# A change to a kernel

A Trainium2 kernel in raw Bass. Each change is traced through the code before it is run; then its result is given, and at the end why.

## The inputs

From the reference program:

~~~python
kernel_name = 'mk_adj_resnorm_d2_adj_r2_546a28'
_drawn_inputs = setup_inputs
def setup_inputs(seed: int=0):
    np.random.seed(seed)
    _w = jnp.asarray
    def _rec_inputs():
        import jax
        import jax.numpy as jnp
        _gk = jax.random.key(seed)
        x = -0.0004776 + 1.001 * jax.random.normal(jax.random.fold_in(_gk, 1), (1354, 512), jnp.float32)
        _a = jax.random.bernoulli(jax.random.fold_in(_gk, 2), 0.00295421, (1354, 1354))
        _a = jnp.logical_or(_a, jnp.eye(1354, dtype=bool))
        _af = _a.astype(jnp.float32)
        adj = _af
        return (x, adj)
    x, adj = _rec_inputs()
    def _L0_gnn_setup():
        import jax, jax.numpy as jnp
        import numpy as np
        N, H, E, HEADS = (1500, 512, 10000, 8)
        DK = H // HEADS
        key = jax.random.key(seed)
        k1, k2, k3, k4 = jax.random.split(key, 4)
        inst_feature = jax.random.normal(k1, (N, H), dtype=jnp.float32)
        rel_pair_index = jax.random.randint(k2, (E, 2), 0, N, dtype=jnp.int64)
        agg = jnp.zeros((N, N), dtype=jnp.float32)
        agg = agg.at[rel_pair_index[:, 0], rel_pair_index[:, 1]].set(1.0)
        agg = agg.at[jnp.arange(N), jnp.arange(N)].set(1.0)
        std = float(np.sqrt(2.0 / (H + DK)))
        Wq = jax.random.normal(k3, (H, H), dtype=jnp.float32) * std
        Wk = jax.random.normal(k4, (H, H), dtype=jnp.float32) * std
        bq = jnp.zeros((H,), dtype=jnp.float32)
        bk = jnp.zeros((H,), dtype=jnp.float32)
        return {'inst_feature': inst_feature, 'aggregator_matrix': agg, 'rel_pair_index': rel_pair_index, 'Wq': Wq, 'bq': bq, 'Wk': Wk, 'bk': bk}
    _L0_gnn_all = _L0_gnn_setup()
    _L0_gnn_in = {k: v for k, v in _L0_gnn_all.items() if k in ('rel_pair_index', 'Wq', 'bq', 'Wk', 'bk')}
    del _L0_gnn_all
    def _L1_gnn_setup():
        import jax, jax.numpy as jnp
        import numpy as np
        N = 4096
        IN_FEATURES = 512
        OUT_FEATURES = 512
        key = jax.random.key(seed)
        k_x, k_adj, k_w, k_b = jax.random.split(key, 4)
        x = jax.random.normal(k_x, (N, IN_FEATURES), dtype=jnp.float32)
        adj = jax.random.uniform(k_adj, (N, N), dtype=jnp.float32)
        stdv = 1.0 / np.sqrt(OUT_FEATURES)
        weight = jax.random.uniform(k_w, (IN_FEATURES, OUT_FEATURES), dtype=jnp.float32, minval=-stdv, maxval=stdv)
        bias = jax.random.uniform(k_b, (OUT_FEATURES,), dtype=jnp.float32, minval=-stdv, maxval=stdv)
        return {'x': x, 'adj': adj, 'weight': weight, 'bias': bias}
    _L1_gnn_all = _L1_gnn_setup()
    _L1_gnn_in = {k: v for k, v in _L1_gnn_all.items() if k in ('weight', 'bias')}
    del _L1_gnn_all
    return {'x': x, 'adj': adj, 'L0_gnn_rel_pair_index': _L0_gnn_in['rel_pair_index'], 'L0_gnn_Wq': _L0_gnn_in['Wq'], 'L0_gnn_bq': _L0_gnn_in['bq'], 'L0_gnn_Wk': _L0_gnn_in['Wk'], 'L0_gnn_bk': _L0_gnn_in['bk'], 'L1_gnn_weight': _L1_gnn_in['weight'], 'L1_gnn_bias': _L1_gnn_in['bias']}
def setup_inputs(seed=0):
    import zlib
    import numpy as np
    out = dict(_drawn_inputs(seed))
    spreads = {'L0_gnn_bq': (0.0, 2.0), 'L0_gnn_bk': (0.0, 2.0)}
    factors = {'L0_gnn_Wq': 40.394, 'L0_gnn_Wk': 46.139, 'L1_gnn_bias': 3.95}
    for name, (base, spread) in spreads.items():
        noise = np.random.default_rng([zlib.crc32(name.encode()), seed]).standard_normal(out[name].shape)
        drawn = base * np.exp(spread * noise) if base else spread * noise
        out[name] = jnp.asarray(drawn.astype(out[name].dtype))
    for name, factor in factors.items():
        out[name] = (out[name] * factor).astype(out[name].dtype)
    return out
~~~

## The kernel

This version passes the check below. Parts that the changes do not touch are left out, as marked.

~~~python
import numpy as np
import concourse.bass as bass
from concourse import mybir
from contextlib import ExitStack
N = 1354
H = 512
E = 10000
HEADS = 8
DK = H // HEADS
P = 128
T = (N + P - 1) // P
LAST = N - (T - 1) * P
NP = T * P
KF = H // P
EP = P
EC = -(-E // EP)
SLOTS = 64
TOP = 8
LOOKED = 47
LEFT = EC - LOOKED
EB = 4
WP = P // 2
WORD_ONE = 2.0 ** -6
LOOKS = (LEFT + EB - 1) // EB
HOT_PARTS = 3
FIRST_PARTS = ((0, 3), (3, 6), (6, 9), (9, T))
WORDS_BEFORE = {2: (2,), 3: (3,), 4: (4,), 5: (5, 6), 6: (7, 8), 7: (9, 10)}
CASTS_AFTER = {0: (4,), 1: (5,), 2: (6,), 3: (7, 8), 4: (9,), 5: (10,)}
LOOKS_IN = {8: (0, 1, 2, 3), 9: (4, 5, 6, 7)}
# ... lines 30 to 33 left out
SPANS = [(0, 512), (512, 1024), (1024, N)]
UNITS = KF * len(SPANS)
# ... lines 36 to 43 left out
WS = 256.0
WQS = 16.0
# ... lines 46 to 48 left out
FAR = 4096.0
GONE = -1e30
def resnorm_graph(nc, x, adj, pairs, pairs_left, b_qk, w1, b1, adj_t, adj_cols, wq_t, wk_t, adj_diag, out):
    f32, f16, i32 = mybir.dt.float32, mybir.dt.float16, mybir.dt.int32
# ... lines 53 to 55 left out
    with ExitStack() as ctx:
        def sb(name, shape, dt=f32):
            return ctx.enter_context(nc.sbuf_tensor(name, shape, dt))
        def sem(name):
# ... lines 60 to 76 left out
        wT = sb("wT", [P, 2, KF, H])
# ... lines 78 to 87 left out
        stackL = sb("stackL", [P, NP], f16)
# ... lines 89 to 94 left out
        ident = sb("ident", [P, P])
        ones = sb("ones", [P, P])
        ones16 = sb("ones16", [P, P], f16)
# ... lines 98 to 100 left out
        earlier = sb("earlier", [P, SLOTS])
        col_no = sb("col_no", [P, NP], f16)
# ... lines 103 to 127 left out
        wqk_hi = [a[:, 0:KF * H].rearrange("p (k o) -> p k o", k=KF)
                  for a in (cols[:, :].bitcast(f16), y[:, :, :].rearrange("p a h -> p (a h)").bitcast(f16))]
        wqk_lo = [hot[:, n * KF * H:(n + 1) * KF * H].rearrange("p (k o) -> p k o", k=KF) for n in range(2)]
        top_key = sb("top_key", [P, 2 * TOP])
        top_i = sb("top_i", [P, 4, TOP], i32)
        found = sb("found", [P, TOP])
        top3 = sb("top3", [P, TOP, 3], f16)
        flag = sb("flag", [P, TOP], f16)
        many = sb("many", [P, 1])
        some = sb("some", [P, 1])
        many16 = sb("many16", [P, 1], f16)
        seen = sb("seen", [P, TOP])
        total = sb("total", [P, 1])
        pos = sb("pos", [P, 3, TOP])
        pos16 = sb("pos16", [P, TOP], f16)
        pos_all = ed_cand[0:EP]
        slot = sb("slot", [P, 16])
# ... lines 145 to 148 left out
        def take(n):
            nonlocal at
            at += n
# ... lines 152 to 157 stand in the diff
        xsT, xoT = (a.bitcast(f16).rearrange("p (a n) -> p a n", a=2) for a in (xsT, xoT))
        qk = take(KF * P).rearrange("p (k two g) -> p k two g", k=KF, two=2)
        score = take(HEADS * EXTRA).rearrange("p (h g) -> p h g", h=HEADS)
        assert at <= 3 * KF * H
        bias_row = raw[0:1, 3 * KF * H - 2 * H:3 * KF * H - H]
        bias_hl = raw[0:1, 3 * KF * H - H:3 * KF * H].bitcast(f16).rearrange("p (a h) -> p a h", a=2)
        dT = onehot[:, 0:2 * KF * SLOTS].rearrange("p (a n) -> p a n", a=2)
        mix = xs[:, :, :, :].rearrange("p a t h -> p (a t h)").rearrange("p (a k i) -> p a k i", a=2, k=KF)
        d_adj, d_live, d_mask, d_score = (raw[:, n * N:(n + 1) * N] for n in range(4))
        d_x = raw[:, 4 * N:4 * N + H]
        d_prob, d_share = flat_stage[:, 0:N], flat_stage[:, N:2 * N]
        d_shareT = flat_stage[:, 2 * N:2 * N + NP].rearrange("p (k i) -> p k i", k=T)
# ... lines 170 to 173 left out
        d_no = sb("d_no", [P, 1])
        d_st = sb("d_st", [P, 12])
        d_s = sb("d_s", [P, 24])
# ... lines 177 to 183 stand in the diff
        diag_loaded, counts_stored, idx_ready, edges_looked_up = map(sem, ("diag_loaded", "counts_stored", "idx_ready", "edges_looked_up"))
        row_stored, col_stored, row_spread, col_spread = map(sem, ("row_stored", "col_stored", "row_spread", "col_spread"))
        y_stored = [sem(f"y_stored{i}") for i in range(YS)]
        pad_zeroed, consts, slot_consts, late_consts, bit_eye_ready = map(sem, ("pad_zeroed", "consts", "slot_consts", "late_consts", "bit_eye_ready"))
        dve_step, pool_step, edges_split = map(sem, ("dve_step", "pool_step", "edges_split"))
        x_hi, x_lo, w1_hi, w1_lo = map(sem, ("x_hi", "x_lo", "w1_hi", "w1_lo"))
        first_cast, adj_cast, words_done, words_folded, table_ready = map(sem, ("first_cast", "adj_cast", "words_done", "words_folded", "table_ready"))
        first_loaded = [sem(f"first_loaded{i}") for i in range(len(FIRST_PARTS))]
        hot_ready, looked, picked, selected = map(sem, ("hot_ready", "looked", "picked", "selected"))
        sums_done, coefs_ready = map(sem, ("sums_done", "coefs_ready"))
# ... lines 194 to 200 stand in the diff
        xsub_T, xobj_T, xsT_ready, xoT_ready, q_done, k_done = map(sem, ("xsub_T", "xobj_T", "xsT_ready", "xoT_ready", "q_done", "k_done"))
        xsT_hi, xoT_hi, wqk_hi_ready, wqk_lo_ready = map(sem, ("xsT_hi", "xoT_hi", "wqk_hi_ready", "wqk_lo_ready"))
        cols_in, cols_laid, scores_ready, scores_spread = map(sem, ("cols_in", "cols_laid", "scores_ready", "scores_spread"))
        live_done, exps_in, exps_done, shares_ready, mixed = map(sem, ("live_done", "exps_in", "exps_done", "shares_ready", "mixed"))
        qk_read, change_ready, change_T, dT_hi, dT_lo = map(sem, ("qk_read", "change_ready", "change_T", "dT_hi", "dT_lo"))
        dS_done, right_hi, right_lo, low_ready = map(sem, ("dS_done", "right_hi", "right_lo", "low_ready"))
        bias_row_loaded, bias_split, biased, ones_laid, out_done, z_ready, z_moments, z_root = map(sem, ("bias_row_loaded", "bias_split", "biased", "ones_laid", "out_done", "z_ready", "z_moments", "z_root"))
        z_stats, z_normed, z_half_normed = map(sem, ("z_stats", "z_normed", "z_half_normed"))
        map_clear, map_idx_ready, map_zeroed, map_marked = map(sem, ("map_clear", "map_idx_ready", "map_zeroed", "map_marked"))
        general_in, rows_in, general_step, early_read = map(sem, ("general_in", "rows_in", "general_step", "early_read"))
        turn = sem("turn")
        out_stored = [sem(f"out_stored{i}") for i in range(4)]
        last_stored = [sem(f"last_stored{i}") for i in range(2)]
# ... lines 214 to 227 left out
        def overflow(eng):
            eng.wait_ge(count_ready, 1)
            return eng.If(eng.value_load(count_i[0:1, 0:1], min_val=0, max_val=E) > SLOTS)
        def general_sp(sp):
# ... lines 232 to 238 left out
            sp.wait_ge(map_marked, 16 * EC)
# ... lines 240 to 244 left out
        def general_pool(pool):
            pool.wait_ge(map_idx_ready, 1)
            pool.wait_ge(map_zeroed, 16 * T)
            for c in range(EC):
                nc.gpsimd.indirect_dma_start(
                    out=live_flat, out_offset=bass.IndirectOffsetOnAxis(ap=ed_idx[0:EP, c:c + 1], axis=0),
                    in_=ones[0:EP, 0:1], in_offset=None, bounds_check=N * N - 1, oob_is_err=False).then_inc(map_marked, 16)
                pool.wait_ge(map_marked, 16 * (c + 1))
            pool.wait_ge(turn, FINISHED)
        def general_pe(pe):
            mm = nc.tensor.matmul
# ... lines 256 to 304 left out
        def general_act(act):
# ... lines 306 to 314 left out
            with act.Fori(0, T) as t:
# ... lines 316 to 332 left out
                A.activation(d_st[:, 10:11], d_st[:, 7:8], ACT.Sqrt, bias=eps[:]).then_inc(turn, 1)
                act.wait_ge(turn, at + TAIL + 7)
                A.activation(d_x1, d_y, ACT.Identity, bias=d_st[:, 9:10], scale=d_st[:, 8:9]).then_inc(turn, 1)
            act.wait_ge(turn, FINISHED)
        def general_dve(dve):
# ... lines 338 to 341 left out
            def step(ins):
                nonlocal k
                k += 1
                ins.then_inc(general_step, 1)
                dve.wait_ge(general_step, base + k)
# ... lines 347 to 421 left out
            V.memset(mix[:, :, :, N:NP], 0.0).then_inc(turn, 1)
            with dve.Fori(0, KF) as f:
# ... lines 424 to 427 left out
                for b, (i, j) in enumerate(SPANS):
# ... lines 429 to 431 left out
                    last = V.scalar_tensor_tensor(low, acc[b][:, 0:j - i], 1.0 / XS, high, ALU.mult, ALU.subtract)
# ... lines 433 to 447 left out
        def _(sp):
# ... lines 449 to 457 left out
            sp.dma_start(x_sb[64:LAST, T - 1, :], x[(T - 1) * P + 64:N, :]).then_inc(x_loaded[3], 16)
# ... lines 459 to 479 left out
            sp.dma_start(bias_row[:, :], b1.rearrange("(o h) -> o h", o=1)).then_inc(bias_row_loaded, 16)
# ... lines 481 to 483 left out
            sp.dma_start(wT[:, 0], wq_t.rearrange("(k p) o -> p k o", p=P)).then_inc(wq_loaded, 16)
            sp.dma_start(wT[:, 1], wk_t.rearrange("(k p) o -> p k o", p=P)).then_inc(wk_loaded, 16)
            sp.wait_ge(bias_split, 2)
            sp.dma_start(stackR[BIAS_ROW:BIAS_ROW + 1, :, :], bias_hl[:, :, :]).then_inc(biased, 16)
# ... lines 488 to 500 left out
        def _(pool):
# ... lines 502 to 504 left out
            nc.gpsimd.memset(ones16[:], 1.0).then_inc(pool_step, 1)
            nc.gpsimd.memset(ones[:], 1.0).then_inc(pool_step, 1)
            nc.gpsimd.memset(ident[:], 0.0).then_inc(pool_step, 1)
# ... lines 508 to 516 left out
            nc.gpsimd.affine_select(out=ident[:], in_=ident[:], compare_op=ALU.not_equal, fill=1.0,
                                    base=0, pattern=[[-1, P]], channel_multiplier=1).then_inc(slot_consts, 1)
            nc.gpsimd.affine_select(out=below16[:], in_=ones16[:], compare_op=ALU.is_gt, fill=0.0,
# ... lines 520 to 522 left out
            nc.gpsimd.memset(earlier[:], 1.0).then_inc(late_consts, 1)
            for half in range(2):
                pool.wait_ge(late_consts, 1 + half)
                part = earlier[64 * half:64 * half + 64, :]
                nc.gpsimd.affine_select(out=part, in_=part, compare_op=ALU.is_gt, fill=0.0,
                                        base=0, pattern=[[-1, SLOTS]], channel_multiplier=1).then_inc(late_consts, 1)
            pool.wait_ge(late_consts, 3)
            nc.gpsimd.iota(col_no[:], pattern=[[1, NP]], base=0, channel_multiplier=0,
                           allow_small_or_imprecise_dtypes=True).then_inc(late_consts, 1)
            pool.wait_ge(idx_ready, 1)
            for c in range(LOOKED):
                nc.gpsimd.indirect_dma_start(
                    out=ed_adj[0:EP, c:c + 1], out_offset=None, in_=adj_flat,
                    in_offset=bass.IndirectOffsetOnAxis(ap=ed_idx[0:EP, c:c + 1], axis=0)).then_inc(edges_looked_up, 16)
            pool.wait_ge(top_ready, 1)
            for c in range(TOP):
# ... lines 539 to 547 stand in the diff
                in_offset=bass.IndirectOffsetOnAxis(ap=slot_i[:, 1:2], axis=0)).then_inc(xobj_in, 16)
            nc.gpsimd.indirect_dma_start(
                out=xsub, out_offset=None, in_=x,
# ... lines 551 to 561 left out
            pool.wait_ge(ones_laid, 1)
            for rows_in in (cols_in, xsub_in, xobj_in, gsub_in):
                pool.wait_ge(rows_in, 16)
            nc.gpsimd.tensor_copy(stackL[0:BIAS_ROW, 0:N], col_rows).then_inc(cols_laid, 1)
# ... lines 566 to 569 left out
        def _(act):
# ... lines 571 to 579 left out
            def root(s, floor):
                return nc.scalar.activation(s[:, 10:11], s[:, 7:8], ACT.Sqrt, bias=floor)
            def high_x(g):
                act.wait_ge(x_loaded[g], 16 if g < 3 else 48)
                for t in range(*FIRST_PARTS[g]):
                    nc.scalar.mul(xs[:, 0, t, :], x_sb[:, t, :], XS).then_inc(x_hi, 1)
# ... lines 586 to 590 left out
            for k in range(T):
                nc.scalar.mul(bit_eye[:, k, 0:WP], fold_eye[:], WORD_ONE * 2 ** k).then_inc(bit_eye_ready, 1)
# ... lines 593 to 597 left out
            for i in range(T):
                act.wait_ge(moments_ready, i + 1)
                act.wait_ge(coefs_ready, i + 1)
                root(st[:, i % 2], eps_row[:, i:i + 1]).then_inc(root_ready, 1)
                act.dma_start(sums_dram[i * P:(i + 1) * P, 0:H], y4(i)).then_inc(y_stored[i % YS], 16)
                for t in CASTS_AFTER.get(i, ()):
# ... lines 604 to 609 stand in the diff
                act.wait_ge(x1_ready, i + 1)
                nc.scalar.mul(x1s[:, 0, i, :], x_sb[:, i, :], XS).then_inc(x1_hi, 1)
            def mix_high(u):
# ... lines 613 to 621 stand in the diff
            nc.scalar.mul(wqk_hi[1], wT[:, 1], WQS).then_inc(wqk_hi_ready, 1)
            act.wait_ge(bias_row_loaded, 16)
            nc.scalar.mul(bias_hl[:, 0], bias_row[:, :], WS).then_inc(bias_split, 1)
            for u in range(3):
# ... lines 626 to 633 stand in the diff
            nc.scalar.mul(xsT[:, 0], tr[1][:, 0:KF * SLOTS], XS).then_inc(xsT_hi, 1)
            act.wait_ge(k_done, 1)
            act.wait_ge(bias_loaded, 16)
            for k in range(KF):
                last = nc.scalar.activation(kT_slots[:, k * SLOTS:(k + 1) * SLOTS], tr[2][:, k * SLOTS:(k + 1) * SLOTS],
# ... lines 639 to 663 stand in the diff
            for t in range(T):
                act.wait_ge(z_moments, t + 1)
                root(st[:, t % 2], eps[:]).then_inc(z_root, 1)
                act.wait_ge(z_stats, t + 1)
                part = y4(t) if t < T - 1 else y4(t)[:, 0:HALF]
                nc.scalar.activation(part, part, ACT.Identity, bias=st[:, t % 2, 9:10],
                                     scale=st[:, t % 2, 8:9]).then_inc(z_normed, 1)
# ... lines 671 to 674 left out
        def _(dve):
            steps = 0
            def step(ins):
                nonlocal steps
                steps += 1
                ins.then_inc(dve_step, 1)
                dve.wait_ge(dve_step, steps)
# ... lines 682 to 714 left out
            def split_x(t):
                dve.wait_ge(x_hi, t + 1)
                V.scalar_tensor_tensor(xs[:, 1, t, :], x_sb[:, t, :], XS, xs[:, 0, t, :],
                                       ALU.mult, ALU.subtract).then_inc(x_lo, 1)
# ... lines 719 to 728 left out
            def coefs(ts):
                dve.wait_ge(dve_step, steps)
                col = slice(ts[0], ts[-1] + 1)
                step(V.scalar_tensor_tensor(gain[:, col], counts[:, col, 0], XS, two_c0[:, col], ALU.mult, ALU.add))
                step(V.reciprocal(gain[:, col], gain[:, col]))
                step(V.tensor_tensor(inv[:, col], gain[:, col], neg_c0[:, col], ALU.mult))
                step(V.tensor_scalar(inv[:, col], inv[:, col], 1.0, None, ALU.add))
                V.scalar_tensor_tensor(eps_row[:, col], inv[:, col], EPS, inv[:, col], ALU.mult, ALU.mult).then_inc(coefs_ready, len(ts))
# ... lines 737 to 742 left out
            def hot_part(n):
                a, b = LEFT * EP * n // HOT_PARTS, LEFT * EP * (n + 1) // HOT_PARTS
                dve.wait_ge(row_spread, 16)
                V.tensor_scalar(hot[:, a:b], hot[:, a:b], row_no[:, 0:1], None, ALU.is_equal).then_inc(hot_ready, 1)
            def pick(n):
                dve.wait_ge(looked, n + 1)
                dve.wait_ge(col_spread, 16)
                part, bank = edge_slice(n), tr[n % 2]
                V.scalar_tensor_tensor(hot[:, part], cols[:, part], row_no[:, 0:1], bank[:, 0:part.stop - part.start],
                                       ALU.is_equal, ALU.mult).then_inc(picked, 1)
            def mix_low(u):
                i, j = SPANS[u // KF]
                dve.wait_ge(mix_hi, u + 1)
                V.scalar_tensor_tensor(mix[:, 1, u % KF, i:j], mix_bank(u)[:, 0:j - i], 1.0 / XS, mix[:, 0, u % KF, i:j],
                                       ALU.mult, ALU.subtract).then_inc(mix_lo, 1)
# ... lines 758 to 771 left out
            def add_sums(i):
                dve.wait_ge(sums_done, i + 1)
                dve.wait_ge(coefs_ready, i + 1)
                if i >= YS:
                    dve.wait_ge(x1_ready, i - YS + 1)
                    dve.wait_ge(y_stored[i % YS], 16 * (i // YS))
                V.scalar_tensor_tensor(y4(i), sum_bank(i)[:, :], gain[:, i:i + 1], x_sb[:, i, :],
                                       ALU.mult, ALU.add).then_inc(y_ready, 1)
                dve.wait_ge(y_ready, i + 1)
                if i >= 2:
                    dve.wait_ge(x1_ready, i - 1)
                moments(st[:, i % 2], y4(i)).then_inc(moments_ready, 1)
# ... lines 784 to 786 left out
            def low_x1(i):
                dve.wait_ge(x1_hi, i + 1)
                V.scalar_tensor_tensor(x1s[:, 1, i, :], x_sb[:, i, :], XS, x1s[:, 0, i, :],
                                       ALU.mult, ALU.subtract).then_inc(x1_lo, 1)
# ... lines 791 to 794 left out
            def left_candidates():
# ... lines 796 to 804 left out
                V.tensor_scalar(ti[:, 3], pos[0:EP, 0], -1.0, 0.0, ALU.add, ALU.max).then_inc(top_ready, 1)
            def left_over():
                step(V.scalar_tensor_tensor(ed_junk[0:EP, LOOKED:EC], left_cand, 0.0, ones[0:EP, 0:LEFT], ALU.is_gt, ALU.mult, accum_out=many[0:EP]))
                step(V.tensor_scalar(many[0:EP], many[0:EP], float(TOP), FAR, ALU.is_gt, ALU.mult))
            def top_candidates():
                nonlocal steps
                dve.wait_ge(edges_looked_up, 16 * LOOKED)
                V.scalar_tensor_tensor(cand[:, 0:LOOKED], ed_adj[0:EP], 1.0, ekey[:, 0:LOOKED], ALU.is_equal, ALU.mult).then_inc(dve_step, 1)
                steps += 1
                dve.wait_ge(top_found, 16 * TOP)
                step(V.scalar_tensor_tensor(cand[:, LOOKED:LOOKED + TOP], got, 1.0, left_key, ALU.is_equal, ALU.mult))
                step(V.max(best, cand[:, 0:LOOKED + TOP]))
                V.tensor_scalar(flag[0:EP], best, 0.0, None, ALU.is_gt).then_inc(flags_ready, 1)
# ... lines 818 to 823 left out
                steps += 3
            def many_candidates():
                step(V.scalar_tensor_tensor(ed_junk[0:EP, 0:LOOKED + TOP], cand[:, 0:LOOKED + TOP], 0.0, ones[0:EP, 0:LOOKED + TOP],
# ... lines 827 to 836 stand in the diff
                    dve.wait_ge(dve_step, steps)
                    V.tensor_scalar(fold_in[:, 0, :], folded[:], 2 ** T - 1, None, ALU.bitwise_and).then_inc(dve_step, 1)
                    V.tensor_scalar(fold_in[:, 1, :], folded[:], T, None, ALU.logical_shift_right).then_inc(dve_step, 1)
# ... lines 840 to 873 stand in the diff
            dve.wait_ge(numbered, 1)
            tot = acc[3][:, TOT:TOT + TOP]
            step(V.tensor_tensor_scan(seen[:], ones[:, 0:TOP], tot, 0.0, ALU.mult, ALU.add))
            step(V.tensor_tensor(pos[:, 0], seen[:], tot, ALU.subtract))
            step(V.tensor_tensor(pos[:, 1], pos[:, 0], acc[3][:, PRE:PRE + TOP], ALU.add))
            step(V.tensor_tensor(pos16[0:EP], pos[0:EP, 1], pos[0:EP, 2], ALU.add))
            V.tensor_tensor(onehot[0:EP].rearrange("p (f c) -> p f c", f=P), pos16[0:EP].unsqueeze(1).broadcast_to([EP, P, TOP]),
                            slot_no[0:EP], ALU.is_equal).then_inc(onehot_ready, 1)
            many_candidates()
# ... lines 883 to 907 stand in the diff
            step(V.tensor_tensor_reduce(out=junk, in0=same[:, 0:SLOTS], in1=earlier[:], scale=1.0, scalar=0.0,
                                        op0=ALU.mult, op1=ALU.max, accum_out=dup_row))
            step(V.tensor_tensor_reduce(out=junk, in0=keq, in1=earlier[:], scale=1.0, scalar=0.0,
                                        op0=ALU.mult, op1=ALU.max, accum_out=dup_key))
# ... lines 912 to 919 stand in the diff
            V.scalar_tensor_tensor(xsT[:, 1], tr[1][:, 0:KF * SLOTS], XS, xsT[:, 0], ALU.mult, ALU.subtract).then_inc(xsT_ready, 1)
            dve.wait_ge(w1_hi, 1)
            V.scalar_tensor_tensor(whl[:, 1], w1_raw, WS, whl[:, 0], ALU.mult, ALU.subtract).then_inc(w1_lo, 1)
# ... lines 923 to 925 left out
            for k in range(KF):
                last = V.scalar_tensor_tensor(qk[:, k], tr[1][:, k * SLOTS:(k + 1) * SLOTS].unsqueeze(1).broadcast_to([P, 2, SLOTS]),
                                              bias_q[:, k:k + 1],
# ... lines 929 to 935 stand in the diff
            dve.wait_ge(dots_done, 1)
            step(V.tensor_scalar(sc, tr[2][:, 0:HEADS], 1.0 / (XS * WQS * np.sqrt(DK)), keep, ALU.mult, ALU.mult))
            step(V.tensor_scalar(sc, sc, gone, None, ALU.add))
            V.tensor_tensor(spread[0:64].rearrange("p (h g) -> p h g", h=HEADS), eye.unsqueeze(1).broadcast_to([64, HEADS, SLOTS]),
                            sc[0:64].unsqueeze(2).broadcast_to([64, HEADS, SLOTS]), ALU.mult).then_inc(scores_ready, 1)
            step(V.tensor_scalar(keq, same[:, 0:SLOTS], -1.0, -GONE, ALU.add, ALU.mult))
# ... lines 942 to 945 left out
            dve.wait_ge(scores_spread, 1)
            step(V.tensor_tensor(score[:, :, 0:SLOTS], tr[1][:, :].rearrange("p (h g) -> p h g", h=HEADS),
                                 keq.unsqueeze(1).broadcast_to([P, HEADS, SLOTS]), ALU.add))
# ... lines 949 to 955 stand in the diff
            plain, off = slot[:, 7:8], slot[:, 9:10]
            step(V.tensor_tensor(off, gsub[:, H:H + 1], aii, ALU.subtract))
            step(V.tensor_tensor(plain, off, tr[2][:, HEADS:HEADS + 1], ALU.subtract))
# ... lines 959 to 980 left out
            step(V.tensor_tensor(vv, cdw[:, 2:3], cdw[:, 0:1], ALU.subtract))
            step(V.tensor_tensor(vv, vv, keep, ALU.mult))
            V.tensor_scalar(vsame[0:64], same[0:64], vv[0:64], None, ALU.mult).then_inc(shares_ready, 1)
            n = small[:, 64:68]
            step(V.tensor_tensor(n[:, 0:1], cdw[:, 0:1], aii, ALU.mult))
            step(V.scalar_tensor_tensor(n[:, 1:2], cdw[:, 1:2], 1.0, n[:, 0:1], ALU.add, ALU.subtract))
            step(V.tensor_scalar(n[:, 2:3], both, cdw[:, 0:1], 1.0 / A0, ALU.mult, ALU.mult))
# ... lines 988 to 998 stand in the diff
            dve.wait_ge(slot_root, 2)
            step(scale_shift(norm_b))
# ... lines 1001 to 1008 stand in the diff
            V.scalar_tensor_tensor(stackR[64:P, 1, :], dx1[64:P, :], WS, stackR[64:P, 0, :], ALU.mult, ALU.subtract).then_inc(right_lo, 1)
# ... lines 1010 to 1015 stand in the diff
            def finish_stats(t):
                dve.wait_ge(z_root, t + 1)
                scale_shift(st[:, t % 2]).then_inc(z_stats, 1)
            for t in range(T - 1):
# ... lines 1020 to 1022 left out
                V.scalar_tensor_tensor(y4(t), out_bank(t)[:, :], 1.0 / WS, x_sb[:, OUT_ORDER[t], :], ALU.mult, ALU.add).then_inc(z_ready, 1)
# ... lines 1024 to 1031 left out
            for n, (a, b) in enumerate(LAST_PARTS):
                part = y4(t)[:, a:b]
                dve.wait_ge(out_done, T + n)
                V.scalar_tensor_tensor(part, last_bank(n)[:, 0:b - a], 1.0 / WS, x_sb[:, OUT_ORDER[t], a:b],
# ... lines 1036 to 1050 left out
        def _(pe):
            mm = nc.tensor.matmul
# ... lines 1053 to 1071 left out
            def look(n):
# ... lines 1073 to 1077 left out
                if n >= 2:
                    pe.wait_ge(picked, n - 1)
                mm(tr[n % 2][:, 0:part.stop - part.start], table[:], hot[:, part], start=True, stop=True).then_inc(looked, 1)
# ... lines 1081 to 1083 left out
            for g, (a, b) in enumerate(FIRST_PARTS):
                ks = range(a, b)
# ... lines 1086 to 1096 left out
            def select(n):
                pe.wait_ge(picked, n + 1)
# ... lines 1099 to 1102 left out
            for i in range(2, T):
# ... lines 1104 to 1107 left out
                looks = LOOKS_IN.get(i, ())
                for n, (a, b) in enumerate(zip(LOOK_AT, LOOK_AT[1:] + (T,))):
                    if looks:
                        look(looks[n])
                    sum_neighbours(i, range(a, b), range(2))
                    if i == T - 1 and n == 0:
                        for c in range(LOOKS):
                            select(c)
            def mix_rows(first, last):
                for u, k in MIX_ORDER[first:last]:
                    i, j = SPANS[u // KF]
                    f = u % KF
                    if k == 0 and 2 <= u < 4:
                        pe.wait_ge(y_ready, T - 3 + u)
                    elif k == 0 and u >= 4:
                        pe.wait_ge(mix_lo, u - 3)
                    if u == 0:
                        pe.wait_ge(x1_lo, k + 1)
                    for half in range(2):
                        ins = mm(mix_bank(u)[:, 0:j - i], x1s[0:width[k], half, k, f * P:(f + 1) * P], adjT[0:width[k], k, i:j],
# ... lines 1128 to 1158 stand in the diff
                    for k in range(KF):
                        for m, (w, a) in enumerate(((hi, 0), (hi, 1), (lo, 0))):
                            last = mm(bank[:, o * SLOTS:(o + 1) * SLOTS], w[:, k, o * P:(o + 1) * P],
# ... lines 1162 to 1189 stand in the diff
                for n, (a, b) in enumerate(((0, 0), (0, 1), (1, 0))):
# ... lines 1191 to 1197 stand in the diff
                    for m, (a, b) in enumerate(((0, 0), (0, 1), (1, 0))):
                        last = mm(bank, mix[:, a, k, t * P:(t + 1) * P], whl[:, b, k, columns], start=(k == 0 and m == 0), stop=False)
                return last
# ... lines 1201 to 1203 left out
            with overflow(pe):
                for n in range(EARLY):
                    mm(out_bank(n)[:, :], ones16[:], whl[:, 0, 0, :], start=False, stop=True)
# ... lines 1207 to 1209 left out
            def correct(bank, n, columns):
# ... lines 1211 to 1217 left out
                for half in range(2):
                    last = mm(bank, stackL[:, t * P:(t + 1) * P], stackR[:, half, columns], start=False, stop=(half == 1))
# ... lines 1220 to 1267 left out
~~~

## The check

Each version is built for the chip and then run in the instruction-level simulator with its race detector on. The run must end, and the outputs must be finite and agree with the reference within bounds. A version can fail by a data race, a semaphore race, a deadlock, NaN or inf, wrong values, a read of memory that it has not written, or a refusal by the build. The simulator fills memory that was never written with NaN and refuses most reads of bytes that still belong to an earlier tile.

## Change 1, to the kernel above

~~~diff
--- before.py
+++ after.py
@@ -152,6 +152,7 @@
             return raw[:, at - n:at]
         EXTRA = SLOTS + 3
         xsub, xobj, spread, same, keq, vsame, small = map(take, (H, H, H, P, SLOTS, P, 80))
+        subs16 = spread.bitcast(f16)
         head_of = take(2)
         gsub, q, kk, dx1 = map(take, (GW, H, H, H))
         xsT, xoT, kT_slots = (take(KF * SLOTS) for _ in range(3))
@@ -177,7 +178,7 @@
         tr = [ctx.enter_context(nc.psum_tensor(f"tr{i}", [P, 512], f32)) for i in range(3)]
         tr16 = [b[:, :].bitcast(f16) for b in tr]
         acc = [ctx.enter_context(nc.psum_tensor(f"acc{i}", [P, 512], f32)) for i in range(5)]
-        WORD, PRE, TOT, MANY, CMP = 0, EC, EC + TOP, EC + 2 * TOP, EC + 2 * TOP + 4
+        WORD, PRE, TOT, CMP = 0, EC, EC + TOP, EC + 2 * TOP + 4
         edges_loaded, left_loaded, w1_loaded, wq_loaded, wk_loaded, bias_loaded = map(sem, ("edges_loaded", "left_loaded", "w1_loaded", "wq_loaded", "wk_loaded", "bias_loaded"))
         x_loaded = [sem(f"x_loaded{i}") for i in range(4)]
         adj_loaded = [sem(f"adj_loaded{i}") for i in range(RING)]
@@ -194,7 +195,7 @@
         y_ready, stats_ready, x1_ready, x1_hi, x1_lo = map(sem, ("y_ready", "stats_ready", "x1_ready", "x1_hi", "x1_lo"))
         mix_done, mix_hi, mix_lo, keys_ready, dots_done = map(sem, ("mix_done", "mix_hi", "mix_lo", "keys_ready", "dots_done"))
         moments_ready, root_ready, slot_moments, slot_root = map(sem, ("moments_ready", "root_ready", "slot_moments", "slot_root"))
-        top_ready, top_found, flags_ready, numbered, many_ready, onehot_ready, compacted = map(sem, ("top_ready", "top_found", "flags_ready", "numbered", "many_ready", "onehot_ready", "compacted"))
+        top_ready, top_found, flags_ready, numbered, many_ready, many_counted, onehot_ready, compacted = map(sem, ("top_ready", "top_found", "flags_ready", "numbered", "many_ready", "many_counted", "onehot_ready", "compacted"))
         count_ready = sem("count_ready")
         slot_idx_ready, xsub_in, xobj_in, gsub_in = map(sem, ("slot_idx_ready", "xsub_in", "xobj_in", "gsub_in"))
         spread_ready, subs_spread, same_ready = map(sem, ("spread_ready", "subs_spread", "same_ready"))
@@ -539,9 +540,6 @@
                 nc.gpsimd.indirect_dma_start(
                     out=found[0:EP, c:c + 1], out_offset=None, in_=adj_flat,
                     in_offset=bass.IndirectOffsetOnAxis(ap=top_i[0:EP, 3, c:c + 1], axis=0)).then_inc(top_found, 16)
-            pool.wait_ge(edges_looked_up, 16 * LOOKED)
-            pool.wait_ge(top_found, 16 * TOP)
-            nc.gpsimd.memset(stackL[0:64, :], 1.0).then_inc(ones_laid, 1)
             pool.wait_ge(slot_idx_ready, 1)
             nc.gpsimd.indirect_dma_start(
                 out=xobj, out_offset=None, in_=x,
@@ -604,6 +602,10 @@
                     cast_adj(t)
                 if i == T - 1:
                     act.dma_start(sums_dram.rearrange("(t p) c -> p t c", p=P)[:, :, H:GW], counts[:, :, :]).then_inc(counts_stored, 16)
+                if i == T - 2:
+                    act.wait_ge(picked, LOOKS)
+                    act.wait_ge(wq_loaded, 16)
+                    nc.scalar.mul(wqk_hi[0], wT[:, 0], WQS).then_inc(wqk_hi_ready, 1)
                 act.wait_ge(stats_ready, i + 1)
                 nc.scalar.activation(x_sb[:, i, :], y4(i), ACT.Identity, bias=st[:, i % 2, 9:10],
                                      scale=st[:, i % 2, 8:9]).then_inc(x1_ready, 1)
@@ -613,9 +615,6 @@
                 i, j = SPANS[u // KF]
                 act.wait_ge(mix_done, u + 1)
                 nc.scalar.mul(mix[:, 0, u % KF, i:j], mix_bank(u)[:, 0:j - i], 1.0 / XS).then_inc(mix_hi, 1)
-            act.wait_ge(picked, LOOKS)
-            act.wait_ge(wq_loaded, 16)
-            nc.scalar.mul(wqk_hi[0], wT[:, 0], WQS).then_inc(wqk_hi_ready, 1)
             for b in range(2):
                 act.wait_ge(y_stored[b], 16 * len(range(b, T, YS)))
             act.wait_ge(wk_loaded, 16)
@@ -626,8 +625,9 @@
                 mix_high(u)
             act.wait_ge(w1_loaded, 16)
             nc.scalar.mul(whl[:, 0], w1_raw, WS).then_inc(w1_hi, 1)
-            for u in range(3, 5):
-                mix_high(u)
+            act.wait_ge(late_consts, 4)
+            nc.scalar.activation(stackL[0:64, :], col_no[0:64, :], ACT.Identity, bias=ones[0:64, 0:1], scale=0.0).then_inc(ones_laid, 1)
+            mix_high(3)
             act.wait_ge(xobj_T, 1)
             nc.scalar.mul(xoT[:, 0], tr[2][:, 0:KF * SLOTS], XS).then_inc(xoT_hi, 1)
             act.wait_ge(xsub_T, 1)
@@ -639,25 +639,26 @@
                                             ACT.Identity, bias=bias_col[:, 1, k:k + 1], scale=1.0 / (XS * WQS))
             last.then_inc(keys_ready, 1)
             nc.scalar.activation(table_loader[:, 1:2], eps[:], ACT.Exp)
+            mix_high(4)
             mix_high(5)
-            mix_high(6)
             act.wait_ge(exps_in, 1)
             nc.scalar.activation(score, score, ACT.Exp).then_inc(exps_done, 1)
             nc.scalar.activation(table_loader[:, 2:3], eps[:], ACT.Sqrt)
             act.wait_ge(slot_moments, 1)
             root(st[:, 0], eps[:]).then_inc(slot_root, 1)
+            mix_high(6)
             mix_high(7)
-            mix_high(8)
             act.wait_ge(slot_moments, 2)
             root(st[:, 1], eps[:]).then_inc(slot_root, 1)
+            mix_high(8)
             mix_high(9)
-            mix_high(10)
             act.wait_ge(change_T, 1)
             nc.scalar.mul(dT[:, 0, :], tr[0][:, 0:KF * SLOTS], XS).then_inc(dT_hi, 1)
             act.wait_ge(change_ready, 1)
             nc.scalar.mul(stackR[64:P, 0, :], dx1[64:P, :], WS).then_inc(right_hi, 1)
             act.wait_ge(dS_done, 1)
             nc.scalar.mul(stackR[0:BIAS_ROW, 0, :], tr[2][0:BIAS_ROW, :], 1.0 / XS).then_inc(right_hi, 1)
+            mix_high(10)
             mix_high(11)
             with overflow(act):
                 general_act(act)
@@ -827,10 +828,14 @@
                                             ALU.is_gt, ALU.mult, accum_out=some[0:EP]))
                 V.tensor_scalar(many16[0:EP], some[0:EP], many[0:EP], float(TOP), ALU.add, ALU.is_gt).then_inc(many_ready, 1)
             for i in range(T):
-                if i == T - 1:
-                    low_x1(T - 2)
+                looks = LOOKS_IN.get(i + 1, ())
+                for n in looks[:1]:
+                    pick(n)
+                if i == T - 2:
+                    coefs(WORDS_BEFORE[7])
+                add_sums(i)
+                if i == T - 2:
                     left_candidates()
-                add_sums(i)
                 for t in WORDS_BEFORE.get(i + 1, ()):
                     fold(t)
                 if i == 6:
@@ -840,34 +845,37 @@
                     steps += 2
                     dve.wait_ge(dve_step, steps)
                     V.tensor_copy(table[:], fold_in[:, :, :].rearrange("p a w -> p (a w)")).then_inc(table_ready, 1)
-                if i + 1 in WORDS_BEFORE:
+                if i + 1 in WORDS_BEFORE and i != 6:
                     coefs(WORDS_BEFORE[i + 1])
-                looks = LOOKS_IN.get(i + 1, ())
-                for n in looks[:1]:
+                for n in looks[1:2]:
                     pick(n)
+                if i == T - 1:
+                    low_x1(T - 2)
                 scale_shift_of(i)
-                for n in looks[1:2]:
+                for n in looks[2:3]:
                     pick(n)
                 if 1 <= i < T - 1:
                     low_x1(i - 1)
-                for n in looks[2:]:
+                for n in looks[3:]:
                     pick(n)
                 if 4 <= i < 4 + HOT_PARTS:
                     hot_part(i - 4)
+            def low_weights(n, ks):
+                dve.wait_ge(wqk_hi_ready, n + 1)
+                for k in ks:
+                    V.scalar_tensor_tensor(wqk_lo[n][:, k], wT[:, n, k], WQS, wqk_hi[n][:, k], ALU.mult, ALU.subtract).then_inc(wqk_lo_ready, 1)
+            left_over()
+            V.memset(mix[:, :, :, N:NP], 0.0)
+            low_weights(0, range(0, 2))
             low_x1(T - 1)
-            V.memset(mix[:, :, :, N:NP], 0.0)
-            left_over()
-            for n in range(2):
-                dve.wait_ge(wqk_hi_ready, n + 1)
-                V.scalar_tensor_tensor(wqk_lo[n], wT[:, n], WQS, wqk_hi[n], ALU.mult, ALU.subtract).then_inc(wqk_lo_ready, 1)
-                mix_low(n)
+            low_weights(0, range(2, KF))
+            low_weights(1, range(KF))
             dve.wait_ge(slot_consts, 3)
             step(V.tensor_copy(slot_no[:, :, :], slot_of[:, :].unsqueeze(2).broadcast_to([P, P, TOP])))
             dve.wait_ge(bias_loaded, 16)
             step(V.tensor_scalar(bias_q[:, :], bias_col[:, 0, :], XS * WQS, None, ALU.mult))
-            mix_low(2)
-            dve.wait_ge(bias_split, 1)
-            V.scalar_tensor_tensor(bias_hl[:, 1], bias_row[:, :], WS, bias_hl[:, 0], ALU.mult, ALU.subtract).then_inc(bias_split, 1)
+            for u in range(2):
+                mix_low(u)
             top_candidates()
             dve.wait_ge(flags_ready, 1)
             step(V.tensor_scalar(pos[0:EP, 2], flag[0:EP], -FAR, FAR, ALU.mult, ALU.add))
@@ -883,25 +891,25 @@
             dve.wait_ge(compacted, 1)
             step(V.tensor_copy(slot[:, 0:3], acc[3][:, CMP:CMP + 3]))
             V.tensor_copy(slot_i[:], slot[:, 0:2]).then_inc(slot_idx_ready, 1)
-            step(V.scalar_tensor_tensor(total[:], acc[3][:, MANY:MANY + 1], 2.0 * SLOTS, seen[:, TOP - 1:TOP], ALU.mult, ALU.add))
+            sub, col, valid = slot[:, 3:4], slot[:, 1:2], slot[:, 2:3]
+            step(V.tensor_scalar(slot[:, 5:6], valid, -1.0, FAR, ALU.add, ALU.mult))
+            step(V.tensor_tensor(sub, slot[:, 0:1], slot[:, 5:6], ALU.add))
+            eye = ident[0:64, 0:64]
+            step(V.tensor_scalar(subs16[0:64, 0:64], eye, sub[0:64], None, ALU.mult))
+            step(V.tensor_scalar(subs16[0:64, 64:128], eye, sub[0:64], None, ALU.mult))
+            V.tensor_scalar(subs16[0:64, 128:192], eye, col[0:64], None, ALU.mult).then_inc(spread_ready, 1)
+            dve.wait_ge(many_counted, 1)
+            step(V.scalar_tensor_tensor(total[:], tr[1][:, 0:1], 2.0 * SLOTS, seen[:, TOP - 1:TOP], ALU.mult, ALU.add))
             V.tensor_scalar(count_i[:], total[:], float(E), None, ALU.min).then_inc(count_ready, 1)
             step(V.tensor_scalar(fits, total[:], float(SLOTS), None, ALU.is_le))
-            sub, key, valid = slot[:, 3:4], slot[:, 4:5], slot[:, 2:3]
-            step(V.tensor_scalar(slot[:, 5:6], valid, -1.0, FAR, ALU.add, ALU.mult))
-            step(V.tensor_tensor(sub, slot[:, 0:1], slot[:, 5:6], ALU.add))
-            step(V.scalar_tensor_tensor(key, sub, 2048.0, slot[:, 1:2], ALU.mult, ALU.add))
-            eye = ident[0:64, 0:64]
-            step(V.tensor_scalar(spread[0:64, 0:64], eye, sub[0:64], None, ALU.mult))
-            step(V.tensor_scalar(spread[0:64, 64:128], eye, sub[0:64], None, ALU.mult))
-            V.tensor_scalar(spread[0:64, 128:192], eye, key[0:64], None, ALU.mult).then_inc(spread_ready, 1)
             dve.wait_ge(late_consts, 4)
             V.tensor_scalar(stackL[64:P, :], col_no[64:P, :], sub[64:P], None, ALU.is_equal).then_inc(low_ready, 1)
-            mix_low(3)
+            mix_low(2)
             V.tensor_scalar(head_of[:, 0:1], row_no[:, 0:1], float(DK), None, ALU.is_lt)
             V.tensor_scalar(head_of[:, 1:2], row_no[:, 0:1], float(DK), None, ALU.is_ge)
             dve.wait_ge(subs_spread, 1)
             step(V.tensor_scalar(same, tr[0][:, 0:P], sub, None, ALU.is_equal))
-            V.tensor_scalar(keq, tr[0][:, P:P + SLOTS], key, None, ALU.is_equal).then_inc(same_ready, 1)
+            V.scalar_tensor_tensor(keq, tr[0][:, P:P + SLOTS], col, same[:, 0:SLOTS], ALU.is_equal, ALU.mult).then_inc(same_ready, 1)
             dve.wait_ge(same_ready, 1)
             dup_row, dup_key, rep, keep = small[:, 0:1], small[:, 1:2], small[:, 2:3], small[:, 3:4]
             junk = small[:, 16:80]
@@ -912,8 +920,9 @@
             step(V.scalar_tensor_tensor(rep, dup_row, 0.0, valid, ALU.is_equal, ALU.mult))
             step(V.tensor_tensor(rep, rep, fits, ALU.mult))
             step(V.scalar_tensor_tensor(keep, dup_key, 0.0, valid, ALU.is_equal, ALU.mult))
-            dve.wait_ge(xobj_T, 1)
-            mix_low(4)
+            dve.wait_ge(bias_split, 1)
+            V.scalar_tensor_tensor(bias_hl[:, 1], bias_row[:, :], WS, bias_hl[:, 0], ALU.mult, ALU.subtract).then_inc(bias_split, 1)
+            mix_low(3)
             dve.wait_ge(xoT_hi, 1)
             V.scalar_tensor_tensor(xoT[:, 1], tr[2][:, 0:KF * SLOTS], XS, xoT[:, 0], ALU.mult, ALU.subtract).then_inc(xoT_ready, 1)
             dve.wait_ge(xsT_hi, 1)
@@ -929,7 +938,7 @@
                                               kT_slots[:, k * SLOTS:(k + 1) * SLOTS].unsqueeze(1).broadcast_to([P, 2, SLOTS]),
                                               ALU.add, ALU.mult)
             last.then_inc(qk_read, 1)
-            mix_low(5)
+            mix_low(4)
             sc = small[:, 4:12]
             gone = slot[:, 6:7]
             step(V.tensor_scalar(gone, keep, -1.0, -GONE, ALU.add, ALU.mult))
@@ -949,7 +958,7 @@
             top = small[:, 16:24]
             step(V.reduce_max(top, score[:, :, 0:SLOTS + 2], AX.X))
             V.tensor_tensor(score, score, top.unsqueeze(2).broadcast_to([P, HEADS, EXTRA]), ALU.subtract).then_inc(exps_in, 1)
-            mix_low(6)
+            mix_low(5)
             dve.wait_ge(gsub_in, 16)
             dve.wait_ge(live_done, 1)
             aii = gsub[:, H + 1:H + 2]
@@ -988,11 +997,11 @@
             step(V.tensor_tensor(n[:, 3:4], n[:, 1:2], n[:, 2:3], ALU.subtract))
             step(V.tensor_scalar(q, xsub, n[:, 3:4], None, ALU.mult))
             step(V.scalar_tensor_tensor(q, gsub[:, 0:H], n[:, 2:3], q, ALU.mult, ALU.add))
-            mix_low(7)
+            mix_low(6)
             dve.wait_ge(mixed, 1)
             step(V.tensor_tensor(q, q, tr[2][:, :], ALU.add))
             moments(norm_b, q).then_inc(slot_moments, 1)
-            mix_low(8)
+            mix_low(7)
             dve.wait_ge(slot_root, 1)
             step(scale_shift(norm_a))
             step(V.tensor_scalar(kk, kk, norm_a[:, 8:9], norm_a[:, 9:10], ALU.mult, ALU.add))
@@ -1001,8 +1010,8 @@
             step(V.tensor_scalar(q, q, norm_b[:, 8:9], norm_b[:, 9:10], ALU.mult, ALU.add))
             step(V.tensor_tensor(dx1, q, kk, ALU.subtract))
             V.tensor_scalar(dx1, dx1, rep, None, ALU.mult).then_inc(change_ready, 1)
+            mix_low(8)
             mix_low(9)
-            mix_low(10)
             dve.wait_ge(dT_hi, 1)
             V.scalar_tensor_tensor(dT[:, 1, :], tr[0][:, 0:KF * SLOTS], XS, dT[:, 0, :], ALU.mult, ALU.subtract).then_inc(dT_lo, 1)
             dve.wait_ge(right_hi, 1)
@@ -1010,6 +1019,7 @@
             dve.wait_ge(right_hi, 2)
             V.scalar_tensor_tensor(stackR[0:BIAS_ROW, 1, :], tr[2][0:BIAS_ROW, :], 1.0 / XS, stackR[0:BIAS_ROW, 0, :],
                                    ALU.mult, ALU.subtract).then_inc(right_lo, 1)
+            mix_low(10)
             mix_low(11)
             with overflow(dve):
                 general_dve(dve)
@@ -1128,31 +1138,32 @@
                                  start=(k == 0 and half == 0), stop=(k == T - 1 and half == 1))
                     if k == T - 1:
                         ins.then_inc(mix_done, 1)
-            mix_rows(0, 43)
+            mix_rows(0, 31)
             pe.wait_ge(flags_ready, 1)
             mm(acc[3][:, PRE:PRE + TOP], below16[0:EP, :], flag[0:EP, :], start=True, stop=True)
             mm(acc[3][:, TOT:TOT + TOP], ones16[0:EP, :], flag[0:EP, :], start=True, stop=True).then_inc(numbered, 1)
-            mix_rows(43, 48)
+            mix_rows(31, 37)
             pe.wait_ge(onehot_ready, 1)
-            pe.wait_ge(many_ready, 1)
-            mm(acc[3][:, MANY:MANY + 1], ones16[0:EP, :], many16[0:EP, :], start=True, stop=True)
             for c in range(TOP):
                 last = mm(acc[3][:, CMP:CMP + 3], onehot[0:EP, c:P * TOP:TOP], top3[0:EP, c, :], start=(c == 0), stop=(c == TOP - 1))
             last.then_inc(compacted, 1)
-            mix_rows(48, 54)
+            pe.wait_ge(many_ready, 1)
+            mm(tr[1][:, 0:1], ones16[0:EP, :], many16[0:EP, :], start=True, stop=True).then_inc(many_counted, 1)
+            mix_rows(37, 42)
             pe.wait_ge(spread_ready, 1)
-            mm(tr[0][:, 0:192], ones[0:64, :], spread[0:64, 0:192], start=True, stop=True).then_inc(subs_spread, 1)
-            mix_rows(54, 60)
+            mm(tr[0][:, 0:192], ones16[0:64, :], subs16[0:64, 0:192], start=True, stop=True).then_inc(subs_spread, 1)
+            mix_rows(42, 49)
             pe.wait_ge(xobj_in, 16)
             for k in range(KF):
                 last = nc.tensor.transpose(tr[2][:, k * SLOTS:(k + 1) * SLOTS], xobj[0:64, k * P:(k + 1) * P], ident[0:64, 0:64])
             last.then_inc(xobj_T, 1)
-            mix_rows(60, 63)
+            mix_rows(49, 52)
             pe.wait_ge(xsub_in, 16)
+            pe.wait_ge(count_ready, 1)
             for k in range(KF):
                 last = nc.tensor.transpose(tr[1][:, k * SLOTS:(k + 1) * SLOTS], xsub[0:64, k * P:(k + 1) * P], ident[0:64, 0:64])
             last.then_inc(xsub_T, 1)
-            mix_rows(63, 66)
+            mix_rows(52, 55)
             def project(bank, n, rows_T):
                 hi, lo = wqk_hi[n], wqk_lo[n]
                 for o in range(KF):
@@ -1162,28 +1173,28 @@
                                       rows_T[:, a, k * SLOTS:(k + 1) * SLOTS], start=(k == 0 and m == 0), stop=(k == KF - 1 and m == 2))
                 return last
             pe.wait_ge(xoT_ready, 1)
-            pe.wait_ge(wqk_lo_ready, 2)
+            pe.wait_ge(wqk_lo_ready, 2 * KF)
             project(tr[2], 1, xoT).then_inc(k_done, 1)
             pe.wait_ge(xsT_ready, 1)
             project(tr[1], 0, xsT).then_inc(q_done, 1)
-            mix_rows(66, 71)
+            mix_rows(55, 60)
             pe.wait_ge(qk_read, 1)
             for k in range(KF):
                 last = mm(tr[2][:, 2 * k:2 * k + 2], qk[:, k].rearrange("p two g -> p (two g)"), head_of, start=True, stop=True)
             last.then_inc(dots_done, 1)
-            mix_rows(71, 76)
+            mix_rows(60, 65)
             pe.wait_ge(scores_ready, 1)
             mm(tr[1][:, :], ones[0:64, :], spread[0:64, :], start=True, stop=True).then_inc(scores_spread, 1)
             mm(tr[2][:, HEADS:HEADS + 1], same[0:64, :], small[0:64, 3:4], start=True, stop=True).then_inc(live_done, 1)
-            mix_rows(76, 99)
+            mix_rows(65, 84)
             pe.wait_ge(shares_ready, 1)
             mm(tr[2][:, :], vsame[0:64, :], xobj[0:64, :], start=True, stop=True).then_inc(mixed, 1)
-            mix_rows(99, 124)
+            mix_rows(84, 111)
             pe.wait_ge(change_ready, 1)
             for k in range(KF):
                 last = nc.tensor.transpose(tr[0][:, k * SLOTS:(k + 1) * SLOTS], dx1[0:64, k * P:(k + 1) * P], ident[0:64, 0:64])
             last.then_inc(change_T, 1)
-            mix_rows(124, 129)
+            mix_rows(111, 116)
             pe.wait_ge(dT_lo, 1)
             pe.wait_ge(w1_lo, 1)
             for k in range(KF):
@@ -1191,7 +1202,7 @@
                     last = mm(tr[2][0:64, :], dT[:, a, k * SLOTS:(k + 1) * SLOTS], whl[:, b, k, :],
                               start=(k == 0 and n == 0), stop=(k == KF - 1 and n == 2))
             last.then_inc(dS_done, 1)
-            mix_rows(129, UNITS * T)
+            mix_rows(116, UNITS * T)
             def weigh(bank, n, columns):
                 t = OUT_ORDER[n]
                 for k in range(KF):
~~~

### Trace

1. Hunks in order.
 - `subs16`: an f16 view of `spread`.
 - `MANY` leaves acc[3]; `many_counted` is added.
 - Pool loses two waits and the `memset` of `stackL[0:64]`.
 - ACT makes `wqk_hi[0]` inside its loop at i=T-2, writes the ones of `stackL`, and has its `mix_high` calls spread later.
 - DVE moves picks, `coefs(WORDS_BEFORE[7])`, `left_candidates`, low weights (4 increments per matrix), the bias split, the spread and count order, `keq`, and its `mix_low` calls.
 - PE: new row break points, the count in tr[1], an fp16 spread matmul, a `count_ready` wait, and `wqk_lo_ready` of 2*KF.

2. Constants: T = 11, EC = 79, LEFT = 32, LOOKS = 8, UNITS = 12, 132 mix rows.

3. `subs16`: 512 fp32 columns give 1024 f16 columns and 192 are used. Do the values survive f16? Valid rows and columns are at most 1353, below 2048, so exact. An invalid slot gives 0 - 4096 = -4096, a power of two, exact. Each matmul column sums one nonzero product and zeros, into fp32. `ones16[0:64, :]` matches the f16 moving operand. The fp32 rewrite of `spread` comes after DVE has waited on `subs_spread`, so PE has finished reading.

4. `keq`: `is_equal` with `col`, times `same[:, 0:SLOTS]`. Equality of row and column is what sub*2048+col tested. `same` comes through `step`, so it is complete. One PSUM tensor input and one SBUF input are legal. No visible line still uses `key` or `MANY`; left-out lines cannot be checked.

5. The count in tr[1]. Who used the bank before? Looks 1, 3, 5, 7, read by `pick`. `select(7)` waits `picked` 8, so PE is behind those reads. PE writes, increments `many_counted`; DVE waits for it and reads in a `step`, then increments `count_ready`. The next tr[1] writer is the `xsub` transposes, now behind `pe.wait_ge(count_ready, 1)`. DVE sends `many_ready` before waiting `compacted` and `many_counted`, so there is no cycle. `fits` is computed before `rep` uses it.

6. acc[3]: PE writes CMP after `onehot_ready`, which follows DVE's stepped reads of TOT and PRE. DVE reads CMP after `compacted`, and PE's next write goes to tr[1]. No bank conflict appears.

7. `stackL[0:64]` on ACT: 0.0 * `col_no` + 1. Is `col_no` written? `act.wait_ge(late_consts, 4)`: memset 1, two selects 3, iota 4. `ones` is memset before `ident`, and the `ident` select needs that earlier work; its wait lies in left-out lines, but Pool is far past it at the iota. `col_no` is finite, so 0 times it is 0. Pool waits `ones_laid` before its copy into rows 0 to BIAS_ROW; DVE writes only 64:P. The removed Pool waits are still implied by `slot_idx_ready`, because `top_candidates` waits both `edges_looked_up` and `top_found` first.

8. Picks. PE looks 0-3 at i=8, 4-7 at i=9. DVE at i=7: pick 0, `add_sums(7)`, pick 1, stats, pick 2, `low_x1(6)`, pick 3. PE look 2 needs `picked` 1 and look 3 needs 2: satisfied. DVE at i=8 begins with pick 4, before `add_sums(8)`; PE reaches look 4 after finishing sum 8. Its own wait in left-out lines would block only if it needed y_ready 9 there, which means one sum bank; units 2 and 3 wait y_ready 10 and 11 separately, so at least two banks are in use. No block is shown.

9. ACT at i=9 waits `picked` 8. DVE makes pick 7 at i=8, needing `root_ready` 9 and `x1_hi` 8, both from earlier ACT trips. The bytes of `cols` are last read by the picks, so `wqk_hi[0]` may overwrite them. `wq_loaded` comes from an SP load whose preceding waits are not shown.

10. `coefs((9, 10))` now runs at i=9 before `add_sums(9)`, which waits 10. Earlier groups supply 9 for i=8. ACT at i=9 waits 10, which DVE gives without ACT's help.

11. `left_candidates` after `add_sums(9)`: its selection wait is unseen, but PE selects in i=10 after part 0, and nothing shown in PE needs DVE's i=9 statistics first. `low_weights` overwrite `hot`, after both this and `left_over`. Count: 4 + 4 = 8 = 2*KF. The second matrix waits `wqk_hi_ready` 2, sent after ACT's loop, whose last trip needs moments, coefs and stats 11 from DVE, already sent.

12. The `mix` pad memset now precedes `low_x1(10)`. `mix` is `xs`; PE's last read of it ended at `sums_done` 11, already waited in `add_sums(10)`.

13. Bias split moved later: `bias_hl` sits at raw 5632:6144, while `qk` and `score` are carved up to about 5804. The split precedes both writes. SP's read of `bias_hl` against the `score` write depends on a wait in left-out lines; between the new place and the old, DVE waits for nothing that SP is shown to give after the bias DMA.

14. Mix order is the deadlock risk. MIX_ORDER is not printed. DVE now needs units 0 and 1 before `flags_ready`, and PE waits for that at row 31. With whole units or paired units, both finish by row 22. The old code needed units 0-2 before row 43, finishing by 33. Only an order interleaving all four units to row 43 would hang at 31; then unit 3's wait on y_ready 11 would hold up the early rows.

15. Later stages with units ending at row 11(u+1)-1. Row 44 needs `mix_lo` 1, row 55 needs 2, both sent before the flags. Unit 2 ends at 32, before the stop at 42. Unit 3 ends at 43, before the xobj stop at 49; `mix_low(3)` precedes `xoT_ready`, waited after 54. Unit 4 ends at 54, before the stop at 60. Unit 5 ends at 65, reached after `scores_ready`, which needs no ACT work on it. Unit 6 ends at 76, before the stop at 84. Unit 7 ends at 87 after `mixed`; row 110 needs 7, given by `mix_low(6)`. Units 8 and 9 end at 98 and 109, before the stop at 111. `dT_lo` follows `mix_low(9)`. Row 121 needs `mix_lo` 8, given. Unit 10 ends at 120, after `dS_done`.

16. ACT against DVE: `mix_high(6)` sits after the first `slot_root`, and `mix_low(6)` takes the place where `mix_low(7)` stood with `mix_high(7)` behind that same root. `mix_high(7)` comes before the wait on `slot_moments` 2, which DVE sends before `mix_low(7)`. No cycle.

17. No fault is found. The riskiest new access is the count in tr[1], closed by `pe.wait_ge(count_ready, 1)`; the remaining doubt is the unseen MIX_ORDER at row 31. The forecast is a pass.

Verdict before the run: it passes the check (chance of passing: 80 in 100).

### Result

The version passed the check. It also gave the right result on a Trainium2 chip.

## Why change 1 passed

A near version failed with a data race:

~~~text
PsumBankConflict: PSUM bank conflict (core 0): DVE READ(acc3) and the earlier PE WRITE(acc3) both use PSUM bank 6, partitions 0-31, and nothing orders them: the earlier instruction is PE instruction #560 and engine DVE is only synchronized with PE instructions through #559.
Prior Instruction I-3251 :  PE Matmult wait:S[many_ready]>=1 out=[dt.float32@acc3_set+95:[[512, 128], [1, 1]]] in=[dt.float16@many16_set:[[1, 128], [1, 1]], dt.float16@ones16_set:[[128, 128], [1, 128]]] start_tensor_calc=True stop_tensor_calc=True tile_size=(128, 128) tile_position=(0, 0)  update:S[many_counted]++1
[cut]
~~~

From that version to this one:

~~~diff
--- before.py
+++ after.py
@@ -179,5 +179,5 @@
         tr16 = [b[:, :].bitcast(f16) for b in tr]
         acc = [ctx.enter_context(nc.psum_tensor(f"acc{i}", [P, 512], f32)) for i in range(5)]
-        WORD, PRE, TOT, MANY, CMP = 0, EC, EC + TOP, EC + 2 * TOP, EC + 2 * TOP + 4
+        WORD, PRE, TOT, CMP = 0, EC, EC + TOP, EC + 2 * TOP + 4
         edges_loaded, left_loaded, w1_loaded, wq_loaded, wk_loaded, bias_loaded = map(sem, ("edges_loaded", "left_loaded", "w1_loaded", "wq_loaded", "wk_loaded", "bias_loaded"))
         x_loaded = [sem(f"x_loaded{i}") for i in range(4)]
@@ -900,5 +900,5 @@
             V.tensor_scalar(subs16[0:64, 128:192], eye, col[0:64], None, ALU.mult).then_inc(spread_ready, 1)
             dve.wait_ge(many_counted, 1)
-            step(V.scalar_tensor_tensor(total[:], acc[3][:, MANY:MANY + 1], 2.0 * SLOTS, seen[:, TOP - 1:TOP], ALU.mult, ALU.add))
+            step(V.scalar_tensor_tensor(total[:], tr[1][:, 0:1], 2.0 * SLOTS, seen[:, TOP - 1:TOP], ALU.mult, ALU.add))
             V.tensor_scalar(count_i[:], total[:], float(E), None, ALU.min).then_inc(count_ready, 1)
             step(V.tensor_scalar(fits, total[:], float(SLOTS), None, ALU.is_le))
@@ -1149,5 +1149,5 @@
             last.then_inc(compacted, 1)
             pe.wait_ge(many_ready, 1)
-            mm(acc[3][:, MANY:MANY + 1], ones16[0:EP, :], many16[0:EP, :], start=True, stop=True).then_inc(many_counted, 1)
+            mm(tr[1][:, 0:1], ones16[0:EP, :], many16[0:EP, :], start=True, stop=True).then_inc(many_counted, 1)
             mix_rows(37, 42)
             pe.wait_ge(spread_ready, 1)
@@ -1160,4 +1160,5 @@
             mix_rows(49, 52)
             pe.wait_ge(xsub_in, 16)
+            pe.wait_ge(count_ready, 1)
             for k in range(KF):
                 last = nc.tensor.transpose(tr[1][:, k * SLOTS:(k + 1) * SLOTS], xsub[0:64, k * P:(k + 1) * P], ident[0:64, 0:64])
~~~

The easiest place to break was the count matmul, now issued after `compacted`. In the near version it still wrote `acc[3][:, MANY:MANY + 1]`. DVE, released by `compacted`, was then free to read `acc[3][:, CMP:CMP + 3]` while PE wrote the same bank. The message names this hazard: a DVE read of acc3 and PE instruction #560, whose update is `many_counted`, in bank 6, with DVE synchronized only through #559. That the read is the CMP copy is likely; the message cuts its line off.

The passing version writes `tr[1][:, 0:1]` instead. DVE reads it after `dve.wait_ge(many_counted, 1)`, and PE refills tr[1] only after `pe.wait_ge(count_ready, 1)`. Earlier picks of tr[1] are finished, since `select` waits `picked` up to 8. In the kernel before the change, the MANY matmul stood before the CMP matmuls, so `compacted` covered it too.

The deciding rule is in the message and in the Trainium skill's PSUM page: PE and DVE must not touch one bank and quadrant at once, even at different columns. The page describes this as a hardware error that is not arbitrated. The near version on a chip is not run.

The trace in hindsight. Steps 5 and 6 decided it: the count leaves acc3, and tr[1] is guarded on both sides.

Step 14 is false in "Only an order interleaving all four units to row 43 would hang at 31". Three units taken in turn end after 31, 32 and 33 rows. They would meet the old stop at 43, yet unit 1 would be unfinished at 31, with `mix_low(1)` due before the flags. Its "finishing by 33" does not hold for paired units: with units taken in pairs, unit 2 ends after 43 rows.

Step 14 guessed at MIX_ORDER. Step 15 assumed its whole-unit order. Steps 7, 8, 9, 11 and 13 leaned on left-out waits. The pass settles that no hang arises at row 31 and that the later bias split raises no reported race.

To carry over. When a PE matmul is moved behind the increment that releases a DVE read, check whether it writes the PSUM bank being read, even at other columns. If it moves to another bank, check the earlier readers and the next writer of that bank.
